# Three-layer masked graph attention with MLP outputs and normalization

A Trainium2 kernel in raw Bass, and a series of changes to it. Each change is traced through the code, then its result is given.

The kernel runs three attention layers over 8192 nodes, in 16 blocks of 512 rows with 64 column tiles of 128 each. Sync loads adjacency, weights and features and stores the masks, gpsimd stores the per-layer rows `uv_d` and the block results, vector makes masks, row maxima and most block tails, scalar computes the exponentials and copies out of PSUM, and tensor does the matmuls and transposes. The eight PSUM banks are split into five for scores (`eps`), two for sums (`acc`) and one, `misc`, that is shared by all small transposes and products. Counting semaphores order every crossing between engines, and `step` makes vector wait for its own previous result. Layer 0 starts from node products that are transposed through `misc`, copied to `uvrow0`, stored to `uv_d` and loaded back as the broadcast row `vw` and the block rows `ub`.

## The inputs

The reference program's inputs, by name, type and shape:

~~~text
x: float32 [8192, 64]
adj: int32 [8192, 8192]
L0_gnn_entity_embs: float32 [8192, 64]
L0_gnn_W: float32 [64, 64]
L0_gnn_a: float32 [128, 1]
L1_gnn_W: float32 [2, 64, 64]
L1_gnn_lin_w: float32 [2, 128, 32]
L1_gnn_lin_b: float32 [2, 32]
L1_gnn_attn: float32 [2, 32, 1]
L1_gnn_mlp_w: float32 [192, 64]
L1_gnn_mlp_b: float32 [64]
~~~

## The kernel

This version passes the check below.

~~~python
from contextlib import ExitStack
import concourse.bass as bass
from concourse import mybir
ALU = mybir.AluOpType
ACT = mybir.ActivationFunctionType
F32 = mybir.dt.float32
BF16 = mybir.dt.bfloat16
FP8 = mybir.dt.float8e4
I32 = mybir.dt.int32
U8 = mybir.dt.uint8
ONE8 = 56
AX = mybir.AxisListType.X
P = 128
N = 8192
C = 64
HID = 32
CE = C + 1
NT = N // P
BI = 512
RT = BI // P
NB = N // BI
CH = 8
CW = N // CH
UNITS = CH * RT
MV = 4
SS = 8
NLAYER = 3
ALPHA = 0.2
BIG = 9.0e15
EPS = 1e-5
TS = 4
ES = 5
AHEAD = 3
LAG = 3
ACT_TILES = ((1, 2, 4, 5, 6), (2, 4, 6), (2, 4, 6))
ON_ACT = tuple(frozenset(j for j in range(AHEAD, NT) if j % 7 in ks) for ks in ACT_TILES)
WC = 2 * C + 2
SEQ_SETUP = 4
SEQ_PREP = 4
SEQ_START = 10
SEQ_HEAD = 9
SEQ_TAIL = (9, 5, 9)
T_EVAC = 6
T_TURN = 8
T_A = 10
T_EXP = 14
T_B = 17
T_C = 20
T_HT = 24
T_HTE = 26
T_OUT = 28
T_OUTE = 30
T_Y = 35
T_D = 39
T_UNITS = 56
T_HEAD = 56
T_HEADT = 59
T_ROWS = 60
T_UA = 62
def unit_slots():
    at = {}
    for u in range(UNITS):
        at.setdefault(u * T_UNITS // UNITS, []).append(u)
    return at
UNIT_AT = unit_slots()
UNIT_AT_0 = {(u + 1) * T_UNITS // UNITS: [u] for u in range(UNITS)}
def build(nc, x, adj, ent, W0, a0, W12, lin_w, lin_b, attn, mlp_w, mlp_b, out):
    with ExitStack() as ctx:
        def sb(name, shape, dt=F32):
            return ctx.enter_context(nc.sbuf_tensor(name, shape, dt))
        def ps(name, shape, dt=F32):
            return ctx.enter_context(nc.psum_tensor(name, shape, dt))
        def sem(name):
            return ctx.enter_context(nc.semaphore(name))
        mask_d = [nc.dram_tensor(f"mask_d{m}", [NB, P, RT * N // MV], U8).ap() for m in range(MV)]
        uv_d = nc.dram_tensor("uv_d", [NLAYER, 2, N], F32).ap()
        xy_d = nc.dram_tensor("xy_d", [2, N, 2 * C], F32).ap()
        mask = sb("mask", [P, 2, CH, RT, CW], U8)
        stage = sb("stage", [P, SS, CW], I32)
        vw = sb("vw", [P, N])
        feat = sb("feat", [P, 2, NT, CE])
        prob = sb("prob", [P, TS, BI])
        ub = sb("ub", [P, 2, BI])
        cb = sb("cb", [P, 2, BI])
        ua = sb("ua", [P, 2, BI])
        xin = sb("xin", [P, RT, 2 * C])
        acc_s = sb("acc_s", [CE, BI])
        g = sb("g", [P, RT, CE])
        z = sb("z", [P, RT, C])
        e = sb("e", [P, RT, C])
        hn = sb("hn", [P, RT, C])
        ht = sb("ht", [CE, BI])
        uvrow = sb("uvrow", [2 * RT, P])
        uvrow0 = z[0:NT, :, :].rearrange("t r c -> t (r c)").rearrange("t (s p) -> t s p", s=2)
        vu = sb("vu", [P, 2, RT])
        pj = sb("pj", [P, RT, C])
        v8col = sb("v8col", [P, NT])
        v2col = sb("v2col", [P, NT])
        vucol = sb("vucol", [P, 2, 2, NT])
        nuv = sb("nuv", [P, NT])
        st = sb("st", [P, 16])
        fsum = sb("fsum", [P, CE])
        pw = sb("pw", [P, RT, CH])
        w4 = sb("w4", [P, RT])
        ns = sb("ns", [P, RT])
        nm = sb("nm", [P, RT])
        r1 = sb("r1", [P, RT])
        emp = sb("emp", [P, 2, RT])
        parts = sb("parts", [P, RT, 4], BF16)
        mrow = sb("mrow", [3, 2, BI], BF16)
        rden = sb("rden", [P, RT])
        mom = sb("mom", [P, RT])
        mom2 = sb("mom2", [P, RT])
        half = sb("half", [P, RT])
        rstd = sb("rstd", [P, RT])
        wcat = sb("wcat", [CE, NLAYER, WC])
        w0row = sb("w0row", [P, 2, C])
        q0 = e[0:C, :, :].rearrange("f r c -> f (r c)").rearrange("f (s p) -> f s p", s=2)
        wt = sb("wt", [C, NLAYER, CE])
        q = sb("q", [C, NLAYER, 2])
        lin = sb("lin", [C, 2, 2, HID])
        att = sb("att", [C, 2, HID])
        lbx = sb("lbx", [HID, 2, CE])
        attc = sb("attc", [HID, 2, 2])
        wld = xin[0:C, 0:NLAYER, 0:C]
        junk = sb("junk", [P, 2, CW], U8)
        ident = sb("ident", [P, P])
        identb = sb("identb", [P, P], BF16)
        nbig = sb("nbig", [P, P], BF16)
        ones = sb("ones", [P, P])
        ones3 = sb("ones3", [3, P], BF16)
        eps = ps("eps", [P, ES, BI])
        acc = ps("acc", [P, 2, BI])
        misc = ps("misc", [P, BI])
        miscb = misc[:, :].bitcast(BF16)
        s_w = sem("weights_landed")
        s_zero = sem("memsets_done")
        s_const = sem("constants_done")
        s_wt = sem("w_turned")
        s_wte = sem("w_turned_out")
        s_wuv = sem("wuv_done")
        s_wcat = sem("wcat_done")
        s_x0 = sem("x_landed")
        s_q0 = sem("a_spread")
        s_w0 = sem("w0row_done")
        s_w0e = sem("w0row_out")
        s_prep = sem("prep_steps")
        s_pt = sem("prep_turned")
        s_pte = sem("prep_turned_out")
        s_feat0 = sem("entity_features_landed")
        s_vb = sem("v_rows_landed")
        s_uvst = sem("uv_rows_stored")
        s_fsum = sem("feature_sum_done")
        s_fsume = sem("feature_sum_out")
        s_start = sem("layer_start_done")
        s_stage = [sem(f"adjacency_landed{i}") for i in range(SS)]
        s_mask = sem("mask_unit_made")
        s_unit = sem("unit_minimum_done")
        s_mload = [sem(f"mask_loaded{i}") for i in range(2 * MV)]
        s_mst = [sem(f"mask_stored{i}") for i in range(2 * MV)]
        s_ub = [sem("ub_landed0"), sem("ub_landed1")]
        s_xin = sem("xin_landed")
        s_prime = sem("banks_primed")
        s_fill = sem("scores_started_by_dve")
        s_filla = sem("scores_started_by_act")
        s_z = sem("scores_masked")
        s_p = sem("probs_done")
        s_main = sem("probs_used")
        s_setup = sem("setup_steps")
        s_startseq = sem("layer_start_steps")
        s_headseq = sem("head_steps")
        s_tailseq = [sem(f"tail_steps{l}") for l in range(NLAYER)]
        s_split = sem("maxima_split")
        s_mt = sem("maxima_turned")
        s_mte = sem("maxima_rows_out")
        s_cb = sem("maxima_spread")
        s_cbe = sem("maxima_spread_out")
        s_ua = sem("ua_done")
        s_acce = sem("sums_out")
        s_gt = sem("sums_turned")
        s_ga = sem("tail_a_done")
        s_ex = sem("tail_exp_done")
        s_mom = sem("variance_done")
        s_rstd = sem("rstd_done")
        s_h = sem("features_done")
        s_htt = sem("features_turned")
        s_hte = sem("features_columns_out")
        s_om = sem("next_products")
        s_oe = sem("next_products_out")
        s_y = sem("output_sums_done")
        s_x1 = sem("x1_stored")
        s_mom2 = sem("last_variance_done")
        s_rstd2 = sem("last_rstd_done")
        s_fin = sem("result_done")
        s_out = sem("result_stored")
        def blk(l, b):
            return l * NB + b
        def tile(l, b, j):
            return (l * NB + b) * NT + j
        def freed(l, b, j):
            if j >= ES:
                return tile(l, b, j) - ES + 1
            last = max(i for i in range(NT) if i % ES == j)
            return tile(l, b, last) - NT + 1
        def started(l, b, j, on_act):
            def some(k, n):
                return sum((i in ON_ACT[k]) == on_act for i in range(n))
            return NB * sum(some(k, NT) for k in range(l)) + b * some(l, NT) + some(l, j + 1)
        def ub_count(l, b, par):
            in_layer = 16 * ((b - par) // 2 + 1) if isinstance(b, int) else 8 * (b - par) + 16
            return 16 * l * (NB // 2) + in_layer
        def blocks(eng, body):
            body(0, 0, True, False)
            body(1, 1, True, True)
            body(2, 0, True, True)
            with eng.Fori(0, (NB - 4) // 2) as k:
                body(2 * k + 3, 1, True, True)
                body(2 * k + 4, 0, True, True)
            body(NB - 1, 1, False, True)
        adj_v = adj.rearrange("(b r p) (c w) -> b c r p w", r=RT, p=P, w=CW)
        x_v = x.rearrange("(b r p) c -> b p r c", r=RT, p=P)
        ent_v = ent.rearrange("(b r p) c -> b p r c", r=RT, p=P)
        xy_v = xy_d.rearrange("l (b r p) c -> l b p r c", r=RT, p=P)
        out_v = out.rearrange("(b r p) c -> b p r c", r=RT, p=P)
        block = ctx.enter_context(nc.Block())
        @block.sync
        def _(sp):
            n_w = 0
            def w_load(dst, src):
                sp.dma_start(dst, src).then_inc(s_w, 16)
            sp.wait_ge(s_zero, 4)
            w_load(wld[:, 0, :], W0)
            w_load(wld[:, 1:3, :], W12.rearrange("l f g -> f l g"))
            w_load(wcat[0:C, 0:2, 0:C], W12.rearrange("l f g -> f l g"))
            w_load(wcat[0:C, :, C + 2:WC], mlp_w.rearrange("(l f) g -> f l g", l=NLAYER))
            w_load(wcat[C:CE, 0, C + 2:WC], mlp_b.rearrange("(o g) -> o g", o=1))
            with nc.allow_non_contiguous_dma(reason="a few hundred weights"):
                w_load(q[:, 0, 0:1], a0[C:2 * C, :])
                w_load(q[:, 0, 1:2], a0[0:C, :])
                w_load(lin[:, :, :, :], lin_w.rearrange("l (s f) h -> f l s h", s=2))
                for l in range(2):
                    w_load(att[:, l, :], attn[l].rearrange("h o -> o h").broadcast_to([C, HID]))
                    w_load(lbx[:, l, C:CE], lin_b[l].rearrange("(h o) -> h o", o=1))
                    w_load(attc[:, l, 1:2], attn[l])
            sp.dma_start(feat[:, 0, :, 0:C], ent.rearrange("(t p) c -> p t c", p=P)).then_inc(s_feat0, 16)
            sp.dma_start(feat[:, 1, :, 0:C], x.rearrange("(t p) c -> p t c", p=P)).then_inc(s_x0, 16)
            def ub_load(l, b, par):
                if not (l == 0 and isinstance(b, int) and b < 2):
                    sp.wait_ge(s_z, tile(l, b - 1, 0))
                sp.dma_start(ub[:, par, :], uv_d[l, 1:2, bass.ds(b * BI, BI)].broadcast_to([P, BI])).then_inc(
                    s_ub[par], 16)
            def xin_load(l, b):
                if l == 0:
                    sp.dma_start(xin[:, :, 0:C], x_v[b]).then_inc(s_xin, 16)
                else:
                    sp.dma_start(xin[:, :, :], xy_v[l - 1, b]).then_inc(s_xin, 16)
            def xin_free(l, b):
                if isinstance(b, int) and b == 0 and l != 1:
                    return
                if l < 2:
                    sp.wait_ge(s_x1, 16 * blk(l, b))
                else:
                    sp.wait_ge(s_mom2, b)
            def units(l, b, par):
                if not isinstance(b, int):
                    sp.compute_val(b * (P * RT * N // MV))
                for u in range(UNITS):
                    if u == SS and l == 0 and not (isinstance(b, int) and b == 0):
                        ub_load(l, b, par)
                    c, r = divmod(u, RT)
                    if l == 0:
                        if not (isinstance(b, int) and b == 0 and u < SS):
                            sp.wait_ge(s_mask, blk(0, b) * UNITS + u - SS + 1)
                        sp.dma_start(stage[:, u % SS, :], adj_v[b, c, r]).then_inc(s_stage[u % SS], 16)
                        m, o = divmod(u + 1 - RT, UNITS // MV)
                        if m > 0 and o == 0:
                            store(b, m - 1, par)
                    elif u % (UNITS // MV) == 0:
                        m = u // (UNITS // MV)
                        if not (isinstance(b, int) and b < 2):
                            sp.wait_ge(s_z, tile(l, b - 2, (m + 1) * NT // MV))
                        sp.dma_start(moved(par, m), mask_d[m][b]).then_inc(s_mload[par * MV + m], 16)
                if l == 0:
                    store(b, MV - 1, par)
            def moved(par, m):
                w = CH // MV
                return mask[:, par, m * w:(m + 1) * w, :, :].rearrange("p c r w -> p (c r w)")
            def store(b, m, par):
                sp.wait_ge(s_mask, (b * MV + m + 1) * (UNITS // MV))
                sp.dma_start(mask_d[m][b], moved(par, m)).then_inc(s_mst[par * MV + m], 16)
            for l in range(NLAYER):
                if l == 0:
                    units(0, 0, 0)
                    sp.wait_ge(s_uvst, 32)
                else:
                    sp.wait_ge(s_z, tile(l, 0, 0))
                    if l == 1:
                        for i in range(2 * MV):
                            sp.wait_ge(s_mst[i], 16 * NB // 2)
                    units(l, 0, 0)
                    sp.wait_ge(s_uvst, 32 * (1 + NB * l))
                    sp.wait_ge(s_x1, 16 * NB * l)
                sp.dma_start(vw[:, :], uv_d[l, 0:1, :].broadcast_to([P, N])).then_inc(s_vb, 16)
                ub_load(l, 0, 0)
                def body(b, par, head, tail):
                    if tail:
                        xin_free(l, b - 1)
                        xin_load(l, b - 1)
                    if head:
                        units(l, b + 1, 1 - par)
                        if l > 0:
                            ub_load(l, b + 1, 1 - par)
                blocks(sp, body)
                xin_free(l, NB - 1)
                xin_load(l, NB - 1)
            for i in range(2 * MV):
                sp.wait_ge(s_mst[i], 16 * NB // 2)
            sp.wait_ge(s_uvst, 32 * (1 + 2 * NB))
            sp.wait_ge(s_x1, 16 * 2 * NB)
            sp.wait_ge(s_out, 16 * NB)
        @block.gpsimd
        def _(pool):
            for n, (m, v) in enumerate((
                    (wcat[:, :, :], 0.0), (wt[:, :, :], 0.0), (lbx[:, :, :], 0.0), (attc[:, :, :], 0.0),
                    (half[:, :], -0.5), (ones[:, :], 1.0), (ones3[:, :], 1.0), (ht[C:CE, :], 1.0),
                    (feat[:, :, :, C:CE], 1.0), (identb[:, :], 0.0), (nbig[:, :], 0.0), (ident[:, :], 0.0))):
                nc.gpsimd.memset(m, v).then_inc(s_zero, 1)
                pool.wait_ge(s_zero, n + 1)
            for m, v in ((ident, 1.0), (identb, 1.0), (nbig, -BIG)):
                nc.gpsimd.affine_select(out=m[:, :], in_=m[:, :], compare_op=ALU.not_equal, fill=v, base=0,
                                        pattern=[[-1, P]], channel_multiplier=1).then_inc(s_const, 1)
            pool.wait_ge(s_pte, 1)
            for s in range(2):
                nc.gpsimd.dma_start(uv_d[0, s].rearrange("(t p) -> t p", p=P), uvrow0[:, s, :]).then_inc(s_uvst, 16)
            def tail(l, b):
                if l == 0:
                    pool.wait_ge(s_mom, blk(l, b) + 1)
                    nc.gpsimd.tensor_tensor(rstd[:, :], mom2[:, :], half[:, :], ALU.pow).then_inc(s_rstd, 1)
                if l < 2:
                    pool.wait_ge(s_oe, 4 * blk(l, b) + 4)
                    for s in range(2):
                        nc.gpsimd.dma_start(
                            uv_d[l + 1, s, bass.ds(b * BI, BI)].rearrange("(r p) -> r p", p=P),
                            uvrow[s * RT:(s + 1) * RT, :]).then_inc(s_uvst, 16)
                    pool.wait_ge(s_y, blk(l, b) + 1)
                    nc.gpsimd.dma_start(xy_v[l, b], xin[:, :, :]).then_inc(s_x1, 16)
                else:
                    pool.wait_ge(s_mom2, b + 1)
                    nc.gpsimd.tensor_tensor(rstd[:, :], mom2[:, :], half[:, :], ALU.pow).then_inc(s_rstd2, 1)
                    pool.wait_ge(s_fin, b + 1)
                    nc.gpsimd.dma_start(out_v[b], pj[:, :, :]).then_inc(s_out, 16)
            for l in range(NLAYER):
                with pool.Fori(0, NB) as b:
                    tail(l, b)
        @block.scalar
        def _(act):
            for l in range(NLAYER):
                act.wait_ge(s_wt, l + 1)
                nc.scalar.activation(wt[:, l, 0:C], misc[0:C, 0:C], ACT.Copy).then_inc(s_wte, 1)
            for l in range(1, NLAYER):
                act.wait_ge(s_wuv, l)
                nc.scalar.activation(wcat[:, l - 1, C:C + 2], misc[0:CE, 0:2], ACT.Copy).then_inc(s_wcat, 1)
            act.wait_ge(s_w0, 1)
            nc.scalar.activation(w0row[:, :, :], misc[:, 0:2 * C].rearrange("p (s c) -> p s c", s=2),
                                 ACT.Copy).then_inc(s_w0e, 1)
            act.wait_ge(s_pt, 1)
            nc.scalar.activation(uvrow0, misc[0:NT, 0:2 * P].rearrange("t (s p) -> t s p", s=2),
                                 ACT.Copy).then_inc(s_pte, 1)
            def start_scores(l, b, j, par):
                if not (l == 0 and isinstance(b, int) and b == 0 and j < ES):
                    act.wait_ge(s_p, freed(l, b, j))
                elif j == min(ON_ACT[l]):
                    act.wait_ge(s_prime, 1)
                if j == min(ON_ACT[l]):
                    act.wait_ge(s_ub[par], ub_count(l, b, par))
                nc.scalar.activation(eps[:, j % ES, :], ub[:, par, :], ACT.Relu, bias=v8col[:, j:j + 1],
                                     scale=1.0 - ALPHA).then_inc(s_filla, 1)
            def probs(l, b, j):
                if not (l == 0 and isinstance(b, int) and b == 0 and j < TS):
                    act.wait_ge(s_main, tile(l, b, j) - TS + 1)
                act.wait_ge(s_z, tile(l, b, j) + 1)
                nc.scalar.activation(prob[:, j % TS, :], eps[:, j % ES, :], ACT.Exp,
                                     bias=v2col[:, j:j + 1]).then_inc(s_p, 1)
            def sums_out(l, b, par):
                act.wait_ge(s_main, tile(l, b, NT))
                nc.scalar.activation(acc_s[:, :], acc[0:CE, par, :], ACT.Copy).then_inc(s_acce, 1)
            def tail_exp(l, b):
                act.wait_ge(s_ga, blk(l, b) + 1)
                nc.scalar.activation(e[:, :, :], e[:, :, :], ACT.Exp).then_inc(s_ex, 1)
            def columns_out(l, b):
                act.wait_ge(s_htt, blk(l, b) + 1)
                nc.scalar.activation(ht[0:C, :], misc[0:C, :], ACT.Copy).then_inc(s_hte, 1)
            def products_out(l, b, i):
                act.wait_ge(s_om, 4 * blk(l, b) + i + 1)
                if i < 2:
                    v = misc[:, 0:2 * WC].rearrange("p (r w) -> p r w", w=WC)
                    if l < 2:
                        d = (l + 1) % 2
                        nc.scalar.activation(feat[:, d, bass.ds(b * RT + 2 * i, 2), 0:C], v[:, :, 0:C], ACT.Copy)
                        nc.scalar.activation(vucol[:, d, :, bass.ds(b * RT + 2 * i, 2)].rearrange("p s r -> p r s"),
                                             v[:, :, C:C + 2], ACT.Copy)
                        nc.scalar.activation(vu[:, :, 2 * i:2 * i + 2].rearrange("p s r -> p r s"),
                                             v[:, :, C:C + 2], ACT.Copy)
                    if i == 0:
                        if l == 2 and not (isinstance(b, int) and b == 0):
                            act.wait_ge(s_out, 16 * b)
                        elif not (isinstance(b, int) and b == 0 and l == 0):
                            act.wait_ge(s_y, blk(l, b))
                    nc.scalar.activation(pj[:, 2 * i:2 * i + 2, :], v[:, :, C + 2:WC], ACT.Copy).then_inc(
                        s_oe, 3 if l == 2 and i == 1 else 1)
                elif l < 2:
                    act.wait_ge(s_uvst, 32 * (1 + blk(l, b)))
                    nc.scalar.activation(uvrow[:, :], misc[0:2 * RT, 0:P], ACT.Copy).then_inc(s_oe, 2)
            def maxima_out(l, b, par):
                act.wait_ge(s_mt, blk(l, b) + 1)
                nc.scalar.activation(mrow[:, par, :], miscb[0:3, 0:BI], ACT.Copy).then_inc(s_mte, 1)
            def rows_out(l, b, par):
                act.wait_ge(s_cb, blk(l, b) + 1)
                nc.scalar.activation(cb[:, par, :], misc[:, :], ACT.Copy).then_inc(s_cbe, 1)
            def tail_step(l, b, par, t):
                if t == T_EVAC:
                    sums_out(l, b, par)
                if t == T_EXP:
                    tail_exp(l, b)
                if t == T_HTE:
                    columns_out(l, b)
                for i in range(3 if l < 2 else 2):
                    if t == T_OUTE + 2 * i:
                        products_out(l, b, i)
            for l in range(NLAYER):
                act.wait_ge(s_fsum, l + 1)
                nc.scalar.activation(fsum[:, :], misc[:, 0:CE], ACT.Copy).then_inc(s_fsume, 1)
                maxima_out(l, 0, 0)
                rows_out(l, 0, 0)
                def body(b, par, head, tail):
                    for t in range(NT):
                        if t > 0:
                            probs(l, b, t - 1)
                        elif tail:
                            probs(l, b - 1, NT - 1)
                        if t + AHEAD in ON_ACT[l]:
                            start_scores(l, b, t + AHEAD, par)
                        if tail:
                            tail_step(l, b - 1, 1 - par, t)
                        if head and t == T_HEADT:
                            maxima_out(l, b + 1, 1 - par)
                        if head and t == T_ROWS:
                            rows_out(l, b + 1, 1 - par)
                blocks(act, body)
                probs(l, NB - 1, NT - 1)
                for t in range(NT):
                    tail_step(l, NB - 1, 1, t)
        @block.tensor
        def _(pe):
            pe.wait_ge(s_const, 3)
            pe.wait_ge(s_w, 16 * 14)
            pe.wait_ge(s_setup, SEQ_SETUP)
            for l in range(NLAYER):
                if l:
                    pe.wait_ge(s_wte, l)
                nc.tensor.transpose(misc[0:C, 0:C], wld[:, l, :], ident[0:C, 0:C]).then_inc(s_wt, 1)
            for i in range(ES):
                for r in range(RT):
                    mm = nc.tensor.matmul(eps[:, i, r * P:(r + 1) * P], identb[:, :], identb[:, :], start=(r == 0),
                                          stop=(r == RT - 1), skip_group_check=True)
            mm.then_inc(s_prime, 1)
            pe.wait_ge(s_wte, NLAYER)
            for l in range(1, NLAYER):
                if l > 1:
                    pe.wait_ge(s_wcat, l - 1)
                nc.tensor.matmul(misc[0:CE, 0:2], wt[:, l, :], q[:, l, :], start=True, stop=False)
                nc.tensor.matmul(misc[0:CE, 0:2], lbx[:, l - 1, :], attc[:, l - 1, :], start=False,
                                 stop=True).then_inc(s_wuv, 1)
            pe.wait_ge(s_wcat, 2)
            pe.wait_ge(s_q0, 1)
            for s in range(2):
                mm = nc.tensor.matmul(misc[:, s * C:(s + 1) * C], q0[:, s, :], wt[:, 0, 0:C], start=True, stop=True)
            mm.then_inc(s_w0, 1)
            pe.wait_ge(s_w0e, 1)
            pe.wait_ge(s_prep, SEQ_PREP)
            for s in range(2):
                mm = nc.tensor.transpose(misc[0:NT, s * P:(s + 1) * P], vucol[:, 0, s, :], ident[:, :])
            mm.then_inc(s_pt, 1)
            def wait_started(l, b, j):
                on_act = j in ON_ACT[l]
                pe.wait_ge(s_filla if on_act else s_fill, started(l, b, j, on_act))
            def mask_scores(l, b, j, par):
                on_act = j in ON_ACT[l]
                et = eps[:, j % ES, :]
                c, o = divmod(j * P, CW)
                if on_act:
                    nc.tensor.matmul(et, ones3[:, :], mrow[:, par, :], start=False, stop=False,
                                     skip_group_check=True)
                for r in range(RT):
                    mm = nc.tensor.matmul(et[:, r * P:(r + 1) * P], mask[:, par, c, r, o:o + P].bitcast(FP8),
                                          nbig[:, :], start=False, stop=(r == RT - 1), skip_group_check=True)
                mm.then_inc(s_z, 1)
            def main(l, b, j, par):
                pe.wait_ge(s_p, tile(l, b, j) + 1)
                if j == 0:
                    if not (l == 0 and isinstance(b, int) and b < 2):
                        pe.wait_ge(s_acce, blk(l, b) - 1)
                nc.tensor.matmul(acc[0:CE, par, :], feat[:, l % 2, j, :], prob[:, j % TS, :],
                                 start=(j == 0), stop=(j == NT - 1)).then_inc(s_main, 1)
            def turn_maxima(l, b):
                pe.wait_ge(s_split, blk(l, b) + 1)
                for r in range(RT):
                    mm = nc.tensor.transpose(miscb[0:3, r * P:(r + 1) * P], parts[:, r, 0:3], identb[:, :])
                mm.then_inc(s_mt, 1)
            def spread_maxima(l, b, par):
                pe.wait_ge(s_mte, blk(l, b) + 1)
                nc.tensor.matmul(misc[:, :], ones3[:, :], mrow[:, par, :], start=True, stop=True).then_inc(s_cb, 1)
            def tail_step(l, b, t):
                if t == T_TURN:
                    pe.wait_ge(s_acce, blk(l, b) + 1)
                    for r in range(RT):
                        mm = nc.tensor.transpose(misc[:, r * CE:(r + 1) * CE], acc_s[:, r * P:(r + 1) * P],
                                                 ident[0:CE, 0:CE])
                    mm.then_inc(s_gt, 1)
                if t == T_HT:
                    for r in range(RT):
                        mm = nc.tensor.transpose(misc[0:C, r * P:(r + 1) * P], hn[:, r, :], ident[:, :])
                    mm.then_inc(s_htt, 1)
                for i in range(2):
                    if t == T_OUT + 2 * i:
                        if i == 0:
                            pe.wait_ge(s_hte, blk(l, b) + 1)
                            if not (l == 0 and isinstance(b, int) and b == 0):
                                pe.wait_ge(s_oe, 4 * blk(l, b))
                        else:
                            pe.wait_ge(s_oe, 4 * blk(l, b) + 1)
                        for r in range(2):
                            mm = nc.tensor.matmul(misc[:, r * WC:(r + 1) * WC],
                                                  ht[:, (2 * i + r) * P:(2 * i + r + 1) * P], wcat[:, l, :],
                                                  start=True, stop=True)
                        mm.then_inc(s_om, 3 if l == 2 and i == 1 else 1)
                if t == T_OUT + 4 and l < 2:
                    pe.wait_ge(s_oe, 4 * blk(l, b) + 2)
                    nc.tensor.transpose(misc[0:2 * RT, 0:P], vu[:, :, :].rearrange("p s r -> p (s r)"),
                                        ident[:, :]).then_inc(s_om, 2)
            for l in range(NLAYER):
                if l == 0:
                    pe.wait_ge(s_feat0, 16)
                    pe.wait_ge(s_pte, 1)
                else:
                    pe.wait_ge(s_oe, 4 * blk(l, 0))
                for j in range(NT):
                    mm = nc.tensor.matmul(misc[:, 0:CE], ones[:, :], feat[:, l % 2, j, :], start=(j == 0),
                                          stop=(j == NT - 1))
                mm.then_inc(s_fsum, 1)
                pe.wait_ge(s_fsume, l + 1)
                turn_maxima(l, 0)
                spread_maxima(l, 0, 0)
                def body(b, par, head, tail):
                    for t in range(NT):
                        if tail and t == T_HT:
                            pe.wait_ge(s_h, blk(l, b))
                        wait_started(l, b, t)
                        if t >= LAG:
                            main(l, b, t - LAG, par)
                        elif tail:
                            main(l, b - 1, NT - LAG + t, 1 - par)
                        mask_scores(l, b, t, par)
                        if tail:
                            tail_step(l, b - 1, t)
                        if head and t == T_HEADT:
                            if tail:
                                pe.wait_ge(s_oe, 4 * blk(l, b))
                            turn_maxima(l, b + 1)
                        if head and t == T_ROWS:
                            spread_maxima(l, b + 1, 1 - par)
                blocks(pe, body)
                for t in range(NT - LAG, NT):
                    main(l, NB - 1, t, 1)
                for t in range(NT):
                    if t == T_HT:
                        pe.wait_ge(s_h, blk(l, NB))
                    tail_step(l, NB - 1, t)
        @block.vector
        def _(dve):
            dv = nc.vector
            def step(ins, seq, n):
                ins.then_inc(seq, 1)
                dve.wait_ge(seq, n)
            dve.wait_ge(s_w, 16 * 14)
            for l in range(2):
                for s in range(2):
                    dv.tensor_tensor_reduce(out=acc_s[0:C, (2 * l + s) * HID:(2 * l + s + 1) * HID], in0=lin[:, l, s, :], in1=att[:, l, :], scale=1.0,
                                            scalar=0.0, op0=ALU.mult, op1=ALU.add,
                                            accum_out=q[:, l + 1, 1 - s:2 - s]).then_inc(s_setup, 1)
            dve.wait_ge(s_zero, 12)
            for s in range(2):
                ins = dv.tensor_scalar(q0[:, s, :], ones[0:C, :], q[:, 0, s:s + 1], None, ALU.mult)
            ins.then_inc(s_q0, 1)
            def make_mask(b, par, u):
                c, r = divmod(u, RT)
                dve.wait_ge(s_stage[u % SS], 16 * (b * (UNITS // SS) + u // SS + 1))
                m, o = divmod(u, UNITS // MV)
                if not (isinstance(b, int) and b < 2) and o == 0:
                    dve.wait_ge(s_mst[par * MV + m], 8 * (b - par))
                    dve.wait_ge(s_z, tile(0, b - 1, 0))
                dv.tensor_scalar(mask[:, par, c, r, :], stage[:, u % SS, :], 0, ONE8, ALU.is_le, ALU.mult).then_inc(s_mask, 1)
            def unit_min(l, b, par, u):
                c, r = divmod(u, RT)
                m, o = divmod(u, UNITS // MV)
                if l > 0 and o == 0:
                    landed = 16 * ((b - par) // 2 + 1) if isinstance(b, int) else 8 * (b - par) + 16
                    dve.wait_ge(s_mload[par * MV + m], 16 * (l - 1) * (NB // 2) + landed)
                    dv.memset(st[:, 8 + m:9 + m], 0.0)
                dv.tensor_tensor_reduce(out=junk[:, u % 2, :], in0=mask[:, par, c, r, :], in1=vw[:, c * CW:(c + 1) * CW],
                                        scale=1.0, scalar=2.0, op0=ALU.add, op1=ALU.min,
                                        accum_out=pw[:, r, c:c + 1]).then_inc(s_unit, 1)
            def head(l, b, par, part):
                at = blk(l, b) * SEQ_HEAD
                if part == 0:
                    row_maxima(l, b, par, at)
                if part == 1:
                    split_first(l, b, at)
                if part == 2:
                    split_rest(at)
            def row_maxima(l, b, par, at):
                dve.wait_ge(s_unit, (blk(l, b) + 1) * UNITS)
                step(dv.tensor_reduce(w4[:, :], pw[:, :, :], AX, ALU.min), s_headseq, at + 1)
                step(dv.tensor_scalar(emp[:, par, :], w4[:, :], 1.0, None, ALU.is_ge), s_headseq, at + 2)
                step(dv.scalar_tensor_tensor(ns[:, :], w4[:, :], st[:, 4:5], nuv[:, bass.ds(b * RT, RT)], ALU.mult,
                                             ALU.add), s_headseq, at + 3)
                step(dv.scalar_tensor_tensor(nm[:, :], ns[:, :], ALPHA, ns[:, :], ALU.mult, ALU.min),
                     s_headseq, at + 4)
                step(dv.scalar_tensor_tensor(nm[:, :], vucol[:, l % 2, 1, bass.ds(b * RT, RT)], ALPHA, nm[:, :],
                                             ALU.mult, ALU.add), s_headseq, at + 5)
            def split_first(l, b, at):
                if not (l == 0 and isinstance(b, int) and b == 0):
                    dve.wait_ge(s_mt, blk(l, b))
                step(dv.tensor_copy(parts[:, :, 0], nm[:, :]), s_headseq, at + 6)
                step(dv.tensor_tensor(r1[:, :], nm[:, :], parts[:, :, 0], ALU.subtract), s_headseq, at + 7)
            def split_rest(at):
                step(dv.tensor_copy(parts[:, :, 1], r1[:, :]), s_headseq, at + 8)
                step(dv.tensor_tensor(nm[:, :], r1[:, :], parts[:, :, 1], ALU.subtract), s_headseq, at + 9)
                dv.tensor_copy(parts[:, :, 2], nm[:, :]).then_inc(s_split, 1)
            def spread(a):
                return a.rearrange("p (r o) -> p r o", o=1).broadcast_to([P, RT, C])
            def row_sums_to_means(src, seq, at):
                step(dv.tensor_reduce(mom[:, :], src, AX, ALU.add), seq, at + 1)
                dv.tensor_scalar(mom[:, :], mom[:, :], 1.0 / C, None, ALU.mult).then_inc(seq, 1)
            def variances(src):
                for r in range(RT):
                    ins = dv.tensor_tensor_reduce(out=z[:, r, :], in0=src[:, r, :], in1=src[:, r, :], scale=1.0 / C,
                                                  scalar=EPS, op0=ALU.mult, op1=ALU.add, accum_out=mom2[:, r:r + 1])
                return ins
            def tail_aggregate(l, b, par):
                seq, at = s_tailseq[l], b * SEQ_TAIL[l]
                dve.wait_ge(s_gt, blk(l, b) + 1)
                dve.wait_ge(s_fsume, l + 1)
                for r in range(RT):
                    ins = dv.scalar_tensor_tensor(g[:, r, :], fsum[:, :], emp[:, par, r:r + 1],
                                                  misc[:, r * CE:(r + 1) * CE], ALU.mult, ALU.add)
                step(ins, seq, at + 1)
                dv.reciprocal(rden[:, :], g[:, :, C]).then_inc(seq, 1)
            def tail_elu(l, b):
                seq, at = s_tailseq[l], b * SEQ_TAIL[l]
                dve.wait_ge(seq, at + 2)
                step(dv.tensor_tensor(z[:, :, :], g[:, :, 0:C], spread(rden[:, :]), ALU.mult), seq, at + 3)
                dve.wait_ge(s_xin, 16 * (blk(l, b) + 1))
                if l == 0:
                    step(dv.tensor_tensor(z[:, :, :], z[:, :, :], xin[:, :, 0:C], ALU.add), seq, at + 4)
                if not (l == 0 and isinstance(b, int) and b == 0):
                    dve.wait_ge(s_htt, blk(l, b))
                dv.tensor_scalar(hn[:, :, :], z[:, :, :], 0.0, -1.0, ALU.max, ALU.add)
                dv.tensor_scalar(e[:, :, :], z[:, :, :], 0.0, None, ALU.min).then_inc(s_ga, 1)
            def tail_features(l, b):
                seq, at = s_tailseq[l], b * SEQ_TAIL[l] + (4 if l == 0 else 3)
                dve.wait_ge(s_ex, blk(l, b) + 1)
                step(dv.tensor_tensor(hn[:, :, :], hn[:, :, :], e[:, :, :], ALU.add), seq, at + 1)
                if l == 0:
                    step(dv.tensor_tensor(hn[:, :, :], hn[:, :, :], xin[:, :, 0:C], ALU.add), seq, at + 2)
                    row_sums_to_means(hn[:, :, :], seq, at + 2)
                else:
                    step(dv.tensor_scalar(z[:, :, :], xin[:, :, 0:C], ALPHA, None, ALU.mult), seq, at + 2)
                    dv.scalar_tensor_tensor(hn[:, :, :], hn[:, :, :], 1.0 - ALPHA, z[:, :, :], ALU.mult,
                                            ALU.add).then_inc(s_h, 1)
            def tail_centre(b):
                dve.wait_ge(s_tailseq[0], b * SEQ_TAIL[0] + 8)
                step(dv.tensor_tensor(hn[:, :, :], hn[:, :, :], spread(mom[:, :]), ALU.subtract), s_tailseq[0],
                     b * SEQ_TAIL[0] + 9)
                variances(hn).then_inc(s_mom, 1)
            def tail_norm(b):
                dve.wait_ge(s_rstd, b + 1)
                dv.tensor_tensor(hn[:, :, :], hn[:, :, :], spread(rstd[:, :]), ALU.mult).then_inc(s_h, 1)
            def tail_output(l, b):
                dve.wait_ge(s_oe, 4 * blk(l, b) + 2)
                yb = xin[:, :, C:2 * C]
                if l == 0:
                    dve.wait_ge(s_h, blk(l, b) + 1)
                    dv.tensor_copy(xin[:, :, 0:C], hn[:, :, :])
                    dv.tensor_tensor(yb, hn[:, :, :], pj[:, :, :], ALU.add).then_inc(s_y, 1)
                elif l == 1:
                    dv.tensor_tensor(yb, yb, pj[:, :, :], ALU.add).then_inc(s_y, 1)
                else:
                    seq, at = s_tailseq[l], b * SEQ_TAIL[l] + 5
                    step(dv.tensor_tensor(pj[:, :, :], yb, pj[:, :, :], ALU.add), seq, at + 1)
                    row_sums_to_means(pj[:, :, :], seq, at + 1)
                    dve.wait_ge(seq, at + 3)
                    step(dv.tensor_tensor(pj[:, :, :], pj[:, :, :], spread(mom[:, :]), ALU.subtract), seq, at + 4)
                    variances(pj).then_inc(s_mom2, 1)
            def tail_result(b):
                dve.wait_ge(s_rstd2, b + 1)
                dv.tensor_tensor(pj[:, :, :], pj[:, :, :], spread(rstd[:, :]), ALU.mult).then_inc(s_fin, 1)
            def tail_step(l, b, par, t):
                if t == T_A:
                    tail_aggregate(l, b, par)
                if t == T_A + 1:
                    tail_elu(l, b)
                if t == T_B:
                    tail_features(l, b)
                if t == T_B + 1 and l == 0:
                    tail_centre(b)
                if t == T_C and l == 0:
                    tail_norm(b)
                if t == T_Y:
                    tail_output(l, b)
                if t == T_D and l == 2:
                    tail_result(b)
            def start_scores(l, b, j, par):
                if not (l == 0 and isinstance(b, int) and b == 0 and j < ES):
                    dve.wait_ge(s_p, freed(l, b, j))
                elif j == 0:
                    dve.wait_ge(s_prime, 1)
                dv.scalar_tensor_tensor(eps[:, j % ES, :], ua[:, par, :], v8col[:, j:j + 1], cb[:, par, :],
                                        ALU.add, ALU.max).then_inc(s_fill, 1)
            def add_u(l, b, par):
                dve.wait_ge(s_cbe, blk(l, b) + 1)
                dve.wait_ge(s_ub[par], ub_count(l, b, par))
                dv.scalar_tensor_tensor(ua[:, par, :], ub[:, par, :], 1.0 - ALPHA, cb[:, par, :], ALU.mult,
                                        ALU.add).then_inc(s_ua, 1)
            for l in range(NLAYER):
                if l == 0:
                    dve.wait_ge(s_w0e, 1)
                    dve.wait_ge(s_feat0, 16)
                    for s in range(2):
                        if s == 1:
                            dve.wait_ge(s_x0, 16)
                        w = w0row[:, s, :].rearrange("p (o c) -> p o c", o=1).broadcast_to([P, NT // 4, C])
                        for k in range(4):
                            pr = vw[:, k * (NT // 4) * C:(k + 1) * (NT // 4) * C].rearrange(
                                "p (t c) -> p t c", c=C)
                            src = feat[:, s, k * (NT // 4):(k + 1) * (NT // 4), 0:C]
                            ins = dv.tensor_tensor(pr, src, w, ALU.mult)
                        step(ins, s_prep, 2 * s + 1)
                        step(dv.tensor_reduce(vucol[:, 0, s, :], vw[:, 0:NT * C].rearrange("p (t c) -> p t c", c=C),
                                              AX, ALU.add), s_prep, 2 * s + 2)
                    for u in range(UNITS):
                        make_mask(0, 0, u)
                at = SEQ_START * l
                dve.wait_ge(s_vb, 16 * (l + 1))
                step(dv.tensor_reduce(st[:, 0:1], vw[:, :], AX, ALU.max), s_startseq, at + 1)
                step(dv.tensor_reduce(st[:, 1:2], vw[:, :], AX, ALU.min), s_startseq, at + 2)
                step(dv.tensor_tensor(st[:, 2:3], st[:, 1:2], st[:, 0:1], ALU.subtract), s_startseq, at + 3)
                step(dv.tensor_scalar(st[:, 2:3], st[:, 2:3], 1.001, -1e-30, ALU.mult, ALU.add), s_startseq, at + 4)
                step(dv.reciprocal(st[:, 3:4], st[:, 2:3]), s_startseq, at + 5)
                step(dv.tensor_scalar(st[:, 4:5], st[:, 2:3], -1.0, None, ALU.mult), s_startseq, at + 6)
                step(dv.tensor_scalar(vw[:, :], vw[:, :], st[:, 0:1], st[:, 3:4], ALU.subtract, ALU.mult),
                     s_startseq, at + 7)
                if l == 0:
                    dve.wait_ge(s_prep, SEQ_PREP)
                else:
                    dve.wait_ge(s_oe, 4 * blk(l, 0))
                step(dv.tensor_scalar(nuv[:, :], vucol[:, l % 2, 1, :], st[:, 0:1], -1.0, ALU.add, ALU.mult),
                     s_startseq, at + 8)
                step(dv.tensor_scalar(v8col[:, :], vucol[:, l % 2, 0, :], 1.0 - ALPHA, None, ALU.mult),
                     s_startseq, at + 9)
                step(dv.tensor_scalar(v2col[:, :], vucol[:, l % 2, 0, :], ALPHA, None, ALU.mult),
                     s_startseq, at + 10)
                if l == 0:
                    dve.wait_ge(s_mask, UNITS)
                for u in range(UNITS):
                    if l * NB * UNITS + u > 1:
                        dve.wait_ge(s_unit, blk(l, 0) * UNITS + u - 1)
                    unit_min(l, 0, 0, u)
                for part in range(3):
                    head(l, 0, 0, part)
                add_u(l, 0, 0)
                def body(b, par, head_, tail_):
                    for t in range(NT):
                        for u in (UNIT_AT_0 if l == 0 else UNIT_AT).get(t, []) if head_ else []:
                            dve.wait_ge(s_unit, blk(l, b + 1) * UNITS + u - 1)
                        if t == 0:
                            dve.wait_ge(s_ua, blk(l, b) + 1)
                        if t not in ON_ACT[l]:
                            start_scores(l, b, t, par)
                        if tail_:
                            tail_step(l, b - 1, 1 - par, t)
                        if head_:
                            if l == 0:
                                for u in range(UNITS + 1):
                                    if t == u * T_UNITS // UNITS:
                                        if u > 0:
                                            dve.wait_ge(s_mask, (b + 1) * UNITS + u)
                                        if u < UNITS:
                                            make_mask(b + 1, 1 - par, u)
                                        else:
                                            dv.memset(st[:, 8:9], 0.0)
                                        if u > 0:
                                            unit_min(l, b + 1, 1 - par, u - 1)
                            else:
                                for u in UNIT_AT.get(t, []):
                                    unit_min(l, b + 1, 1 - par, u)
                            if T_HEAD <= t < T_HEAD + 3:
                                head(l, b + 1, 1 - par, t - T_HEAD)
                            if t == T_UA:
                                add_u(l, b + 1, 1 - par)
                blocks(dve, body)
                for t in range(NT):
                    tail_step(l, NB - 1, 1, t)
_INS = ["x", "adj", "L0_gnn_entity_embs", "L0_gnn_W", "L0_gnn_a", "L1_gnn_W", "L1_gnn_lin_w", "L1_gnn_lin_b",
        "L1_gnn_attn", "L1_gnn_mlp_w", "L1_gnn_mlp_b"]
def kernel(**inputs):
    import numpy as _np
    import concourse.bacc as _bacc
    from concourse import mybir as _mybir
    from concourse.bass_utils import run_bass_kernel_spmd as _run
    nc = _bacc.Bacc("TRN2", target_bir_lowering=False, num_devices=1)
    arrays, args = {}, []
    for name in _INS:
        a = _np.ascontiguousarray(inputs[name])
        arrays[f"in_{name}_dram"] = a
        args.append(nc.dram_tensor(f"in_{name}_dram", a.shape, _mybir.dt.from_np(a.dtype), kind="ExternalInput").ap())
    args.append(nc.dram_tensor("out_0_dram", (N, C), F32, kind="ExternalOutput").ap())
    build(nc, *args)
    r = _run(nc, [arrays], core_ids=[0])
    return r.results[0]["out_0_dram"]
~~~

## The check

Each version is built for the chip and then run in the instruction-level simulator with its race detector on. The run must end, and the outputs must be finite and agree with the reference within bounds. A version can fail by a data race (a PSUM bank conflict among them), a semaphore race, a deadlock, NaN or inf, wrong values, a read of memory that it has not written, or a refusal by the build. The simulator fills memory that was never written with NaN and refuses most reads of bytes that still belong to an earlier tile.

## Change 1, to the kernel above

~~~diff
--- before.py
+++ after.py
@@ -23,6 +23,7 @@
 CW = N // CH
 UNITS = CH * RT
 MV = 4
+V_AT = 12
 SS = 8
 NLAYER = 3
 ALPHA = 0.2
@@ -329,8 +330,8 @@
             for m, v in ((ident, 1.0), (identb, 1.0), (nbig, -BIG)):
                 nc.gpsimd.affine_select(out=m[:, :], in_=m[:, :], compare_op=ALU.not_equal, fill=v, base=0,
                                         pattern=[[-1, P]], channel_multiplier=1).then_inc(s_const, 1)
-            pool.wait_ge(s_pte, 1)
             for s in range(2):
+                pool.wait_ge(s_pte, s + 1)
                 nc.gpsimd.dma_start(uv_d[0, s].rearrange("(t p) -> t p", p=P), uvrow0[:, s, :]).then_inc(s_uvst, 16)
             def tail(l, b):
                 if l == 0:
@@ -363,9 +364,9 @@
             act.wait_ge(s_w0, 1)
             nc.scalar.activation(w0row[:, :, :], misc[:, 0:2 * C].rearrange("p (s c) -> p s c", s=2),
                                  ACT.Copy).then_inc(s_w0e, 1)
-            act.wait_ge(s_pt, 1)
-            nc.scalar.activation(uvrow0, misc[0:NT, 0:2 * P].rearrange("t (s p) -> t s p", s=2),
-                                 ACT.Copy).then_inc(s_pte, 1)
+            for s in range(2):
+                act.wait_ge(s_pt, s + 1)
+                nc.scalar.activation(uvrow0[:, s, :], misc[0:NT, 0:P], ACT.Copy).then_inc(s_pte, 1)
             def start_scores(l, b, j, par):
                 if not (l == 0 and isinstance(b, int) and b == 0 and j < ES):
                     act.wait_ge(s_p, freed(l, b, j))
@@ -477,10 +478,11 @@
                 mm = nc.tensor.matmul(misc[:, s * C:(s + 1) * C], q0[:, s, :], wt[:, 0, 0:C], start=True, stop=True)
             mm.then_inc(s_w0, 1)
             pe.wait_ge(s_w0e, 1)
-            pe.wait_ge(s_prep, SEQ_PREP)
             for s in range(2):
-                mm = nc.tensor.transpose(misc[0:NT, s * P:(s + 1) * P], vucol[:, 0, s, :], ident[:, :])
-            mm.then_inc(s_pt, 1)
+                if s == 1:
+                    pe.wait_ge(s_pte, 1)
+                pe.wait_ge(s_prep, 2 * s + 2)
+                nc.tensor.transpose(misc[0:NT, 0:P], vucol[:, 0, s, :], ident[:, :]).then_inc(s_pt, 1)
             def wait_started(l, b, j):
                 on_act = j in ON_ACT[l]
                 pe.wait_ge(s_filla if on_act else s_fill, started(l, b, j, on_act))
~~~

The change splits the turning of the first entity and node products into two passes through `misc[0:NT, 0:P]`, each with its own increments of `s_pt` and `s_pte` and its own store. Two things are to be checked: whether the second transpose overwrites `misc` only after the first copy has read it, and whether the first feature-sum matmul writes `misc` only after the second copy has read it.

The first transpose waits for `s_prep` at 2, the count of the first reduction. Before the second transpose stands `pe.wait_ge(s_pte, 1)`, and the first increment of `s_pte` is attached to the first copy. The second transpose therefore overwrites `misc[0:NT, 0:P]` only when that copy has finished.

The second copy starts on the scalar engine when `s_pt` is 2, and on finishing raises `s_pte` to 2. Tensor's next instructions stand behind `pe.wait_ge(s_feat0, 16)` and `pe.wait_ge(s_pte, 1)`. The entity features landed before the products were made, and `s_pte` has stood at 1 since before the second transpose, so both waits pass at once.

The feature-sum matmuls then write `misc[:, 0:CE]`, 65 columns on 128 partitions, while the copy reads columns 0 to 127 on partitions 0 to 63. `misc` is 512 fp32 wide, one 2 KiB bank. The Trainium skill's page "PSUM — Partial Sum Buffer" forbids two engines on one bank and quadrant at once, and here even the bytes overlap. Nothing orders the two: a data race on `misc`.

Verdict: it fails with a data race.

Result: the version failed with a data race.

~~~text
PsumBankConflict: PSUM bank conflict (core 0): Activation READ(misc) and the earlier PE WRITE(misc) both use PSUM bank 7, partitions 0-31, and nothing orders them: the earlier instruction is PE instruction #41 and engine Activation is only synchronized with PE instructions through #31. Two engines may not access one 2048-byte PSUM bank within the same 32-partition quadrant at the same time, reads included and whether or not their bytes overlap (here partitions 0-127 on PE and 0-63 on Activation): the bank is one single-ported RAM per partition and the hardware does not arbitrate. On trn2 the NEFF runs to completion and NRT reports TRAINIUM_NC_ERROR_TYPE_PSUM_COLLISION (NRT_EXEC_COMPLETED_WITH_ERR, code 1004), a colliding read can return corrupted data and a colliding Activation or DVE write is mostly dropped; measured for every pairing of a PE write, an Activation read or write and a DVE read or write in one block, clean across quadrants and across banks. Order the two with a semaphore wait, or put them on different banks. (neuron-cc's scheduler fences such pairs, in a pass concourse does not run; Tile serializes the accesses to each PSUM bank.)
[cut]
~~~

## Change 2, to the kernel above

~~~diff
--- before.py
+++ after.py
@@ -315,7 +315,7 @@
                 xin_load(l, NB - 1)
             for i in range(2 * MV):
                 sp.wait_ge(s_mst[i], 16 * NB // 2)
-            sp.wait_ge(s_uvst, 32 * (1 + 2 * NB))
+            sp.wait_ge(s_uvst, 16 + 32 * 2 * NB)
             sp.wait_ge(s_x1, 16 * 2 * NB)
             sp.wait_ge(s_out, 16 * NB)
         @block.gpsimd
~~~

The change sets the sync engine's last wait on `s_uvst` to `16 + 32 * 2 * NB` in place of `32 * (1 + 2 * NB)`. Two things are to be checked: whether every store into `uv_d` is known to have landed before the sync program ends, and whether the stores that increment `s_uvst` bring it to at least the new value.

Gpsimd makes two stores into `uv_d` before its layer loops and two in each `tail(l, b)` under `if l < 2:`, each adding 16 to `s_uvst`. Layer 2 makes none. With NB = 16 that is 32 + 2 × 16 × 32 = 1056 in all. The new last wait is 16 + 1024 = 1040, so by itself it leaves 16 increments uncovered.

Sync has already met a stronger wait. In its layer loop, before the `vw` load, stands `sp.wait_ge(s_uvst, 32 * (1 + NB * l))`, which for l = 2 is 32 × 33 = 1056. That is the sum of all increments, so it passes only when every store has landed in full. No line lowers the semaphore, and no store into `uv_d` follows. At the edited line nothing is left to order.

The stores reach 1056, which is above 1040, so the line cannot park. The stores themselves are all issued: the first pair waits for `s_pte` at 1, which the single activation into `uvrow0` supplies.

Verdict: it passes the check.

Result: the version passed the check.

## Change 3, on top of change 2

~~~diff
--- before.py
+++ after.py
@@ -23,6 +23,7 @@
 CW = N // CH
 UNITS = CH * RT
 MV = 4
+V_AT = 12
 SS = 8
 NLAYER = 3
 ALPHA = 0.2
@@ -149,6 +150,7 @@
         s_pte = sem("prep_turned_out")
         s_feat0 = sem("entity_features_landed")
         s_vb = sem("v_rows_landed")
+        s_v0 = sem("first_v_stored")
         s_uvst = sem("uv_rows_stored")
         s_fsum = sem("feature_sum_done")
         s_fsume = sem("feature_sum_out")
@@ -243,7 +245,6 @@
                     w_load(lbx[:, l, C:CE], lin_b[l].rearrange("(h o) -> h o", o=1))
                     w_load(attc[:, l, 1:2], attn[l])
             sp.dma_start(feat[:, 0, :, 0:C], ent.rearrange("(t p) c -> p t c", p=P)).then_inc(s_feat0, 16)
-            sp.dma_start(feat[:, 1, :, 0:C], x.rearrange("(t p) c -> p t c", p=P)).then_inc(s_x0, 16)
             def ub_load(l, b, par):
                 if not (l == 0 and isinstance(b, int) and b < 2):
                     sp.wait_ge(s_z, tile(l, b - 1, 0))
@@ -261,12 +262,19 @@
                     sp.wait_ge(s_x1, 16 * blk(l, b))
                 else:
                     sp.wait_ge(s_mom2, b)
+            def v_load(l):
+                sp.dma_start(vw[:, :], uv_d[l, 0:1, :].broadcast_to([P, N])).then_inc(s_vb, 16)
             def units(l, b, par):
                 if not isinstance(b, int):
                     sp.compute_val(b * (P * RT * N // MV))
                 for u in range(UNITS):
                     if u == SS and l == 0 and not (isinstance(b, int) and b == 0):
                         ub_load(l, b, par)
+                    elif u == SS and l == 0:
+                        sp.dma_start(feat[:, 1, :, 0:C], x.rearrange("(t p) c -> p t c", p=P)).then_inc(s_x0, 16)
+                    elif u == V_AT and l == 0 and isinstance(b, int) and b == 0:
+                        sp.wait_ge(s_v0, 16)
+                        v_load(0)
                     c, r = divmod(u, RT)
                     if l == 0:
                         if not (isinstance(b, int) and b == 0 and u < SS):
@@ -291,16 +299,16 @@
             for l in range(NLAYER):
                 if l == 0:
                     units(0, 0, 0)
-                    sp.wait_ge(s_uvst, 32)
+                    sp.wait_ge(s_uvst, 16)
                 else:
                     sp.wait_ge(s_z, tile(l, 0, 0))
                     if l == 1:
                         for i in range(2 * MV):
                             sp.wait_ge(s_mst[i], 16 * NB // 2)
                     units(l, 0, 0)
-                    sp.wait_ge(s_uvst, 32 * (1 + NB * l))
+                    sp.wait_ge(s_uvst, 16 + 32 * NB * l)
+                    v_load(l)
                     sp.wait_ge(s_x1, 16 * NB * l)
-                sp.dma_start(vw[:, :], uv_d[l, 0:1, :].broadcast_to([P, N])).then_inc(s_vb, 16)
                 ub_load(l, 0, 0)
                 def body(b, par, head, tail):
                     if tail:
@@ -329,9 +337,10 @@
             for m, v in ((ident, 1.0), (identb, 1.0), (nbig, -BIG)):
                 nc.gpsimd.affine_select(out=m[:, :], in_=m[:, :], compare_op=ALU.not_equal, fill=v, base=0,
                                         pattern=[[-1, P]], channel_multiplier=1).then_inc(s_const, 1)
-            pool.wait_ge(s_pte, 1)
             for s in range(2):
-                nc.gpsimd.dma_start(uv_d[0, s].rearrange("(t p) -> t p", p=P), uvrow0[:, s, :]).then_inc(s_uvst, 16)
+                pool.wait_ge(s_pte, s + 1)
+                nc.gpsimd.dma_start(uv_d[0, s].rearrange("(t p) -> t p", p=P), uvrow0[:, s, :]).then_inc(
+                    s_uvst if s else s_v0, 16)
             def tail(l, b):
                 if l == 0:
                     pool.wait_ge(s_mom, blk(l, b) + 1)
@@ -363,9 +372,9 @@
             act.wait_ge(s_w0, 1)
             nc.scalar.activation(w0row[:, :, :], misc[:, 0:2 * C].rearrange("p (s c) -> p s c", s=2),
                                  ACT.Copy).then_inc(s_w0e, 1)
-            act.wait_ge(s_pt, 1)
-            nc.scalar.activation(uvrow0, misc[0:NT, 0:2 * P].rearrange("t (s p) -> t s p", s=2),
-                                 ACT.Copy).then_inc(s_pte, 1)
+            for s in range(2):
+                act.wait_ge(s_pt, s + 1)
+                nc.scalar.activation(uvrow0[:, s, :], misc[0:NT, 0:P], ACT.Copy).then_inc(s_pte, 1)
             def start_scores(l, b, j, par):
                 if not (l == 0 and isinstance(b, int) and b == 0 and j < ES):
                     act.wait_ge(s_p, freed(l, b, j))
@@ -409,7 +418,7 @@
                     nc.scalar.activation(pj[:, 2 * i:2 * i + 2, :], v[:, :, C + 2:WC], ACT.Copy).then_inc(
                         s_oe, 3 if l == 2 and i == 1 else 1)
                 elif l < 2:
-                    act.wait_ge(s_uvst, 32 * (1 + blk(l, b)))
+                    act.wait_ge(s_uvst, 16 + 32 * blk(l, b))
                     nc.scalar.activation(uvrow[:, :], misc[0:2 * RT, 0:P], ACT.Copy).then_inc(s_oe, 2)
             def maxima_out(l, b, par):
                 act.wait_ge(s_mt, blk(l, b) + 1)
@@ -477,10 +486,11 @@
                 mm = nc.tensor.matmul(misc[:, s * C:(s + 1) * C], q0[:, s, :], wt[:, 0, 0:C], start=True, stop=True)
             mm.then_inc(s_w0, 1)
             pe.wait_ge(s_w0e, 1)
-            pe.wait_ge(s_prep, SEQ_PREP)
             for s in range(2):
-                mm = nc.tensor.transpose(misc[0:NT, s * P:(s + 1) * P], vucol[:, 0, s, :], ident[:, :])
-            mm.then_inc(s_pt, 1)
+                if s == 1:
+                    pe.wait_ge(s_pte, 1)
+                pe.wait_ge(s_prep, 2 * s + 2)
+                nc.tensor.transpose(misc[0:NT, 0:P], vucol[:, 0, s, :], ident[:, :]).then_inc(s_pt, 1)
             def wait_started(l, b, j):
                 on_act = j in ON_ACT[l]
                 pe.wait_ge(s_filla if on_act else s_fill, started(l, b, j, on_act))
@@ -541,7 +551,7 @@
             for l in range(NLAYER):
                 if l == 0:
                     pe.wait_ge(s_feat0, 16)
-                    pe.wait_ge(s_pte, 1)
+                    pe.wait_ge(s_pte, 2)
                 else:
                     pe.wait_ge(s_oe, 4 * blk(l, 0))
                 for j in range(NT):
@@ -732,6 +742,12 @@
                 dve.wait_ge(s_ub[par], ub_count(l, b, par))
                 dv.scalar_tensor_tensor(ua[:, par, :], ub[:, par, :], 1.0 - ALPHA, cb[:, par, :], ALU.mult,
                                         ALU.add).then_inc(s_ua, 1)
+            def node_products(s):
+                pr = mask[:, 1, 0:CH // 2, :, :].rearrange("p c r w -> p (c r w)").bitcast(F32).rearrange(
+                    "p (t c) -> p t c", c=C)
+                w = w0row[:, s, :].rearrange("p (o c) -> p o c", o=1).broadcast_to([P, NT, C])
+                step(dv.tensor_tensor(pr, feat[:, s, :, 0:C], w, ALU.mult), s_prep, 2 * s + 1)
+                step(dv.tensor_reduce(vucol[:, 0, s, :], pr, AX, ALU.add), s_prep, 2 * s + 2)
             for l in range(NLAYER):
                 if l == 0:
                     dve.wait_ge(s_w0e, 1)
~~~

The change turns and stores the two rows of `uvrow0` separately, counts the first on `s_v0`, issues the `x` and `vw` loads inside `units`, and defines `node_products`. Two things are to be checked: whether `v_load(0)` overwrites `vw` only after the vector engine's products there have been reduced, and whether every remaining wait on `s_uvst` and `s_pte` matches the new counts.

Vector still forms both products in `vw`. The last reduction is a `step` with `s_prep` 4, so vector waits for it before `make_mask(0, 0, 0)`. Sync issues loads 0 to 7 freely, then the `x` load, and before load 8 waits for `s_mask` at 1. `v_load(0)` stands at u = 12, after that wait and after the store's wait for `s_mask` at 8. Both reductions have thus finished before `vw` is overwritten. The wait for `s_v0` needs only the first row: `s_prep` 2, one transpose, one copy, one store.

`s_uvst` now receives 16 from the second initial store and 32 per block, ending at 16 + 32 × 32 = 1040. The waits read 16 before the first `ub_load`, `16 + 32 * NB * l` before later `v_load(l)`, `16 + 32 * blk(l, b)` before `uvrow` is rewritten, and 1040 at the end, each equal to the stores it must cover.

`s_pte` reaches 2. Gpsimd waits for 1 and 2, tensor for 1 before its second transpose and for 2 before the feature sum, so `misc` is not rewritten under either of these two copies.

Verdict: it passes the check.

Result: the version passed the check.

## Change 4, on top of change 3

~~~diff
--- before.py
+++ after.py
@@ -752,19 +752,12 @@
                 if l == 0:
                     dve.wait_ge(s_w0e, 1)
                     dve.wait_ge(s_feat0, 16)
-                    for s in range(2):
-                        if s == 1:
-                            dve.wait_ge(s_x0, 16)
-                        w = w0row[:, s, :].rearrange("p (o c) -> p o c", o=1).broadcast_to([P, NT // 4, C])
-                        for k in range(4):
-                            pr = vw[:, k * (NT // 4) * C:(k + 1) * (NT // 4) * C].rearrange(
-                                "p (t c) -> p t c", c=C)
-                            src = feat[:, s, k * (NT // 4):(k + 1) * (NT // 4), 0:C]
-                            ins = dv.tensor_tensor(pr, src, w, ALU.mult)
-                        step(ins, s_prep, 2 * s + 1)
-                        step(dv.tensor_reduce(vucol[:, 0, s, :], vw[:, 0:NT * C].rearrange("p (t c) -> p t c", c=C),
-                                              AX, ALU.add), s_prep, 2 * s + 2)
-                    for u in range(UNITS):
+                    node_products(0)
+                    for u in range(SS):
+                        make_mask(0, 0, u)
+                    dve.wait_ge(s_x0, 16)
+                    node_products(1)
+                    for u in range(SS, V_AT):
                         make_mask(0, 0, u)
                 at = SEQ_START * l
                 dve.wait_ge(s_vb, 16 * (l + 1))
@@ -786,9 +779,11 @@
                      s_startseq, at + 9)
                 step(dv.tensor_scalar(v2col[:, :], vucol[:, l % 2, 0, :], ALPHA, None, ALU.mult),
                      s_startseq, at + 10)
-                if l == 0:
-                    dve.wait_ge(s_mask, UNITS)
                 for u in range(UNITS):
+                    if l == 0 and u + V_AT < UNITS:
+                        make_mask(0, 0, u + V_AT)
+                    if l == 0:
+                        dve.wait_ge(s_mask, u + 1)
                     if l * NB * UNITS + u > 1:
                         dve.wait_ge(s_unit, blk(l, 0) * UNITS + u - 1)
                     unit_min(l, 0, 0, u)
~~~

The change calls `node_products`, with scratch in `mask[:, 1]`, before and between groups of `make_mask`, and makes the remaining first-block masks inside the `unit_min` loop. Two things are to be checked: whether the waits on `s_mask`, `s_v0`, `s_vb` and `s_stage` between sync and vector form no cycle, and whether the scratch fits its part of `mask` and is finished with before `make_mask(1, 1, u)` writes there.

Sync issues adjacency loads 0 to 7 freely and the `x` load before load 8's wait. Loads 8 to 11 wait for `s_mask` at 1 to 4 and the store after load 11 for 8; vector makes those eight masks from loads 0 to 7. The wait for `s_v0` at u = 12 needs only `node_products(0)`, one transpose, one copy and one store. Vector makes masks 8 to 11 from loads already issued, then waits for `s_vb`, which `v_load(0)` raises. In the loop, mask u + 12 needs load u + 12, which waits for `s_mask` at u + 5, while u + 12 masks precede it. The stores waiting for 16, 24 and 32 stand behind loads 19, 27 and 31. No circle closes.

The scratch is 4 × 4 × 1024 = 16384 bytes of `mask[:, 1]`, that is 4096 fp32 values, exactly NT × C. Every multiply and reduction is a `step`, so vector waits for each, ending at `s_prep` 4. `make_mask(1, 1, u)` is issued later by the same engine, and loads into `mask` begin only with l = 1.

Verdict: it passes the check.

Result: the version passed the check.

## Change 5, on top of change 3

~~~diff
--- before.py
+++ after.py
@@ -337,10 +337,9 @@
             for m, v in ((ident, 1.0), (identb, 1.0), (nbig, -BIG)):
                 nc.gpsimd.affine_select(out=m[:, :], in_=m[:, :], compare_op=ALU.not_equal, fill=v, base=0,
                                         pattern=[[-1, P]], channel_multiplier=1).then_inc(s_const, 1)
+            pool.wait_ge(s_pte, 1)
             for s in range(2):
-                pool.wait_ge(s_pte, s + 1)
-                nc.gpsimd.dma_start(uv_d[0, s].rearrange("(t p) -> t p", p=P), uvrow0[:, s, :]).then_inc(
-                    s_uvst if s else s_v0, 16)
+                nc.gpsimd.dma_start(uv_d[0, s].rearrange("(t p) -> t p", p=P), uvrow0[:, s, :]).then_inc(s_uvst, 16)
             def tail(l, b):
                 if l == 0:
                     pool.wait_ge(s_mom, blk(l, b) + 1)
@@ -372,9 +371,9 @@
             act.wait_ge(s_w0, 1)
             nc.scalar.activation(w0row[:, :, :], misc[:, 0:2 * C].rearrange("p (s c) -> p s c", s=2),
                                  ACT.Copy).then_inc(s_w0e, 1)
-            for s in range(2):
-                act.wait_ge(s_pt, s + 1)
-                nc.scalar.activation(uvrow0[:, s, :], misc[0:NT, 0:P], ACT.Copy).then_inc(s_pte, 1)
+            act.wait_ge(s_pt, 1)
+            nc.scalar.activation(uvrow0, misc[0:NT, 0:2 * P].rearrange("t (s p) -> t s p", s=2),
+                                 ACT.Copy).then_inc(s_pte, 1)
             def start_scores(l, b, j, par):
                 if not (l == 0 and isinstance(b, int) and b == 0 and j < ES):
                     act.wait_ge(s_p, freed(l, b, j))
@@ -752,19 +751,12 @@
                 if l == 0:
                     dve.wait_ge(s_w0e, 1)
                     dve.wait_ge(s_feat0, 16)
-                    for s in range(2):
-                        if s == 1:
-                            dve.wait_ge(s_x0, 16)
-                        w = w0row[:, s, :].rearrange("p (o c) -> p o c", o=1).broadcast_to([P, NT // 4, C])
-                        for k in range(4):
-                            pr = vw[:, k * (NT // 4) * C:(k + 1) * (NT // 4) * C].rearrange(
-                                "p (t c) -> p t c", c=C)
-                            src = feat[:, s, k * (NT // 4):(k + 1) * (NT // 4), 0:C]
-                            ins = dv.tensor_tensor(pr, src, w, ALU.mult)
-                        step(ins, s_prep, 2 * s + 1)
-                        step(dv.tensor_reduce(vucol[:, 0, s, :], vw[:, 0:NT * C].rearrange("p (t c) -> p t c", c=C),
-                                              AX, ALU.add), s_prep, 2 * s + 2)
-                    for u in range(UNITS):
+                    node_products(0)
+                    for u in range(SS):
+                        make_mask(0, 0, u)
+                    dve.wait_ge(s_x0, 16)
+                    node_products(1)
+                    for u in range(SS, V_AT):
                         make_mask(0, 0, u)
                 at = SEQ_START * l
                 dve.wait_ge(s_vb, 16 * (l + 1))
@@ -786,9 +778,11 @@
                      s_startseq, at + 9)
                 step(dv.tensor_scalar(v2col[:, :], vucol[:, l % 2, 0, :], ALPHA, None, ALU.mult),
                      s_startseq, at + 10)
-                if l == 0:
-                    dve.wait_ge(s_mask, UNITS)
                 for u in range(UNITS):
+                    if l == 0 and u + V_AT < UNITS:
+                        make_mask(0, 0, u + V_AT)
+                    if l == 0:
+                        dve.wait_ge(s_mask, u + 1)
                     if l * NB * UNITS + u > 1:
                         dve.wait_ge(s_unit, blk(l, 0) * UNITS + u - 1)
                     unit_min(l, 0, 0, u)
~~~

The change interleaves `node_products`, `make_mask` and `unit_min` on the vector engine, copies both halves of `uvrow0` in one activation, and counts both stores on `s_uvst`. Two things are to be checked: whether `s_v0` and `s_pte` reach the values that sync and tensor wait for, and whether the activation into `uvrow0` reads only parts of `misc` that the transposes have already written.

Both initial stores now increment `s_uvst`, and no line increments `s_v0`, yet sync keeps `sp.wait_ge(s_v0, 16)` at u = 12. The single activation raises `s_pte` to 1, yet tensor waits for 2 before the feature sum. Either wait would park its engine for good, but neither stands in front of the activation, which needs only `s_pt` at 1.

Tensor still writes both transposes to `misc[0:NT, 0:P]`, each with its own increment of `s_pt`, and holds the second behind `pe.wait_ge(s_pte, 1)`. So at `s_pt` = 1 only columns 0 to 127 carry a transpose. The activation reads `misc[0:NT, 0:2 * P]`, columns 0 to 255.

The earlier writers of `misc` are the weight transposes (columns 0 to 63), the `s_wuv` products (columns 0 and 1) and the `w0row` products (columns 0 to 127). Columns 128 to 255 have never been written. The copy reads unwritten PSUM while other work can still advance, before the machine can fall idle. On a chip the second row would take whatever the bank held.

Verdict: it reads memory that it has not written, or goes out of bounds.

Result: the version read memory that it had not written, or went out of bounds.

~~~text
RuntimeError: Attempt to read data for psum tensor misc (id: 3) accessed memory that's partially uninitialized
~~~

## Change 6, on top of change 3

~~~diff
--- before.py
+++ after.py
@@ -273,7 +273,7 @@
                     elif u == SS and l == 0:
                         sp.dma_start(feat[:, 1, :, 0:C], x.rearrange("(t p) c -> p t c", p=P)).then_inc(s_x0, 16)
                     elif u == V_AT and l == 0 and isinstance(b, int) and b == 0:
-                        sp.wait_ge(s_v0, 16)
+                        sp.wait_ge(s_uvst, 16)
                         v_load(0)
                     c, r = divmod(u, RT)
                     if l == 0:
@@ -752,19 +752,12 @@
                 if l == 0:
                     dve.wait_ge(s_w0e, 1)
                     dve.wait_ge(s_feat0, 16)
-                    for s in range(2):
-                        if s == 1:
-                            dve.wait_ge(s_x0, 16)
-                        w = w0row[:, s, :].rearrange("p (o c) -> p o c", o=1).broadcast_to([P, NT // 4, C])
-                        for k in range(4):
-                            pr = vw[:, k * (NT // 4) * C:(k + 1) * (NT // 4) * C].rearrange(
-                                "p (t c) -> p t c", c=C)
-                            src = feat[:, s, k * (NT // 4):(k + 1) * (NT // 4), 0:C]
-                            ins = dv.tensor_tensor(pr, src, w, ALU.mult)
-                        step(ins, s_prep, 2 * s + 1)
-                        step(dv.tensor_reduce(vucol[:, 0, s, :], vw[:, 0:NT * C].rearrange("p (t c) -> p t c", c=C),
-                                              AX, ALU.add), s_prep, 2 * s + 2)
-                    for u in range(UNITS):
+                    node_products(0)
+                    for u in range(SS):
+                        make_mask(0, 0, u)
+                    dve.wait_ge(s_x0, 16)
+                    node_products(1)
+                    for u in range(SS, V_AT):
                         make_mask(0, 0, u)
                 at = SEQ_START * l
                 dve.wait_ge(s_vb, 16 * (l + 1))
@@ -786,9 +779,11 @@
                      s_startseq, at + 9)
                 step(dv.tensor_scalar(v2col[:, :], vucol[:, l % 2, 0, :], ALPHA, None, ALU.mult),
                      s_startseq, at + 10)
-                if l == 0:
-                    dve.wait_ge(s_mask, UNITS)
                 for u in range(UNITS):
+                    if l == 0 and u + V_AT < UNITS:
+                        make_mask(0, 0, u + V_AT)
+                    if l == 0:
+                        dve.wait_ge(s_mask, u + 1)
                     if l * NB * UNITS + u > 1:
                         dve.wait_ge(s_unit, blk(l, 0) * UNITS + u - 1)
                     unit_min(l, 0, 0, u)
~~~

The change interleaves `node_products`, `make_mask` and `unit_min` on the vector engine, and makes the wait before `v_load(0)` one on `s_uvst` instead of `s_v0`. Two things are to be checked: whether the store counted on `s_uvst` can finish without needing an adjacency load that sync issues after that wait, and whether the store into `uv_d[0, 0]` has landed before `v_load(0)` reads it.

The store counted on `s_uvst` needs `s_pte` at 2, hence the second transpose, hence `s_prep` 4 from `node_products(1)`. Before that call vector runs `node_products(0)` and masks 0 to 7, which use loads 0 to 7, and waits for `s_x0`. Sync issues those loads freely and the `x` load at u = 8 before that turn's wait. Loads 8 to 11 and the store after load 11 need `s_mask` at no more than 8. Nothing that sync issues after the wait at u = 12 is required, so that wait ends, and `v_load(0)` then supplies the `s_vb` for which vector waits after mask 11.

The store into `uv_d[0, 0]` counts on `s_v0`, which nobody awaits. Gpsimd issues it before the second store, on its one software queue. The Trainium skill's page "DMA: Bandwidth & Descriptors" states that for such a DMA all 16 engines post a +1, and that this increment lands only after every earlier write from that engine. `s_uvst` at 16 therefore holds one increment from each engine, behind its share of the first row.

Verdict: it passes the check.

Result: the version passed the check.
